# A change to a kernel

A Trainium2 kernel in raw Bass. Each change is traced through the code before it is run; then its result is given, and at the end why.

## The inputs

From the reference program:

~~~python
kernel_name = 'mk_adaln_d1_jaxref_r8_51a8cb'
~~~

The reference program's inputs, by name, type and shape:

~~~text
L0_attn_hidden_states: float32 [4, 256, 256]
L0_attn_w_k: float32 [512, 256]
L0_attn_w_v: float32 [512, 256]
L0_attn_w_lmk: float32 [32, 256]
L0_attn_w_q_retr: float32 [32, 256]
L0_attn_w_q: float32 [2048, 256]
L0_attn_w_o: float32 [256, 2048]
L0_attn_g_chunk_norm: float32 [256]
L0_attn_g_k_norm: float32 [128]
L0_attn_g_pre_retr: float32 [256]
L0_attn_g_q_retr: float32 [32]
L0_attn_g_lmk: float32 [32]
L0_attn_g_pre: float32 [256]
L0_attn_g_q_norm: float32 [128]
L0_ffn_gate_w: float32 [8, 256]
L0_ffn_w1: float32 [8, 256, 176]
L0_ffn_w2: float32 [8, 176, 256]
L0_ffn_w3: float32 [8, 256, 176]
L0_ffn_sw1: float32 [256, 176]
L0_ffn_sw2: float32 [176, 256]
L0_ffn_sw3: float32 [256, 176]
L0_c: float32 [4, 256]
L0_wmod: float32 [256, 1536]
~~~

## The kernel

This version passes the check below. Parts that the changes do not touch are left out, as marked.

~~~python
from contextlib import ExitStack
import concourse.bass as bass
from concourse import mybir
F32 = mybir.dt.float32
F32R = mybir.dt.float32r
I32 = mybir.dt.int32
ALU = mybir.AluOpType
ACT = mybir.ActivationFunctionType
AX = mybir.AxisListType.X
P = 128
B = 4
L = 256
D = 256
KF = D // P
NT = L // P
# ... lines 16 to 19 left out
S = 32
# ... lines 21 to 30 left out
POOL_CONSTS = 29
# ... lines 32 to 35 left out
S_STEPS = 15
# ... lines 37 to 64 left out
def build(nc, x, xT, wq, wk, wv, wr, wl, wo, gains_d, gains_hd, gains_rd, gateT, cT, wmod, wffn, out):
    with ExitStack() as top:
        def sem(name):
            return top.enter_context(nc.semaphore(name))
        def sb(name, shape, dt=F32, ctx=top):
            return ctx.enter_context(nc.sbuf_tensor(name, shape, dt))
        ps = top.enter_context(nc.psum_tensor("banks", [P, 8, 512], F32))
        SA, SB = 2, 3
        R0, R1, R2 = 4, 5, 6
        OB = 7
# ... lines 75 to 85 left out
        statv = sb("statv", [P, KF, 2])
# ... lines 87 to 100 left out
        sq_all = sb("sq_all", [P, B, KF, L])
# ... lines 102 to 138 left out
        ld_x0, ld_x, ld_xT, ld_gain, ld_c, ld_mod_a, ld_mod_b, ld_k, ld_v, ld_q0, ld_q1, ld_o, ld_gate = (
            sem(n) for n in ("ld_x0", "ld_x", "ld_xT", "ld_gain", "ld_c", "ld_mod_a", "ld_mod_b", "ld_k", "ld_v", "ld_q0", "ld_q1", "ld_o",
# ... lines 141 to 143 left out
        pool_const, gains_ready, silu_steps, mod_product, mod_steps, bank_init, xn_steps = (
            sem(n) for n in ("pool_const", "gains_ready", "silu_steps", "mod_product", "mod_steps", "bank_init", "xn_steps"))
        wk_scaled, wv_scaled, wq_scaled_a, wq_scaled_v = (sem(n) for n in ("wk_scaled", "wv_scaled", "wq_scaled_a", "wq_scaled_v"))
        hT_prod, h_ready, h0_taken, hsq_ready, base_ready, stat_prod, rows_prod, s_steps = (
            sem(n) for n in ("hT_prod", "h_ready", "h0_taken", "hsq_ready", "base_ready", "stat_prod", "rows_prod", "s_steps"))
# ... lines 149 to 153 left out
        pe_retr = steps("pe_retr", ["lmean", "qrT", "scores"])
# ... lines 155 to 191 left out
        ring = [("R", v_kv, "rraw"), ("K0", a_kv, "ksq0"), ("K1", a_kv, "ksq1"), ("tx", v_x2, "xn1"), ("th", v_x2, "h1"),
                ("lmean", v_kv, "lsum"), ("qa0", a_q, "qa0"), ("qb0", a_q, "qb0"), ("qa1", a_q, "qa1"), ("ss0", v_q, "ss0"),
                ("qb1", a_q, "qb1"), ("qrT", v_retr, "lmkT"), ("tg", a_gate, "tanh"), ("kTa", a_kT, "a"), ("kTb", a_kT, "b"),
                ("ss1", v_q, "ss1"), ("qa2", a_q, "qa2"), ("qb2", a_q, "qb2"), ("scores", v_retr, "masked"), ("qa3", a_q, "qa3"),
# ... lines 196 to 199 left out
        def bank(name):
            return ps[:, ring_bank(name), :]
# ... lines 202 to 204 left out
        def _(sp):
# ... lines 206 to 214 left out
            sp.dma_start(xn[:, NT:B * NT, :], x[1:B, :, :].rearrange("b (t p) d -> p (b t) d", p=P)).then_inc(ld_x, 16)
# ... lines 216 to 240 left out
        def _(pool):
# ... lines 242 to 244 left out
            def const(ins):
                nonlocal n
                ins.then_inc(pool_const, 1)
                n += 1
                pool.wait_ge(pool_const, n)
# ... lines 250 to 269 left out
            assert n == POOL_CONSTS, n
# ... lines 271 to 315 left out
            pool.wait_ge(h_ready, KF * B)
# ... lines 317 to 334 left out
        def _(act):
# ... lines 336 to 344 left out
            act.wait_ge(h_ready, KF)
            act.activation(hcur[:, :, :], hT[:, :, 0, :], ACT.Copy).then_inc(h0_taken, 1)
            def h_squares(b):
                act.activation(sq_all[:, b, :, :], hT[:, :, b, :], ACT.Square).then_inc(hsq_ready, 1)
            h_squares(0)
# ... lines 350 to 364 left out
            def queries(b, o, u, m):
                name = f"{'ab'[m]}{u}"
                act.wait_ge(*pe_q.at(b, f"q{name}", o))
                act.wait_ge(*(pe_q.at(b, f"ss{u - 2}", o) if u > 1 else pe_q.at(b, f"ss{u + 2}", o - 1)))
                act.wait_ge(*pe_qk.at(b * HKV, "B", (o - 1) * HKV + u))
                src = bank(f"q{name}")[:, 0:2 * TQ].rearrange("p (h i q) -> p i h q", h=2, q=S)
                act.activation(q_sq[:, u % 2, :, 2 * m:2 * m + 2, :], src, ACT.Square).then_inc(*a_q.does(f"sq{name}"))
                act.activation(qT[:, u, :, 2 * m:2 * m + 2, :], src, ACT.Copy).then_inc(*a_q.does(f"q{name}"))
            def keys_T(b, o):
                act.wait_ge(*pe_qk.at(b * HKV, "B", (o - 1) * HKV + 3))
                for n, name in enumerate("ab"):
                    act.wait_ge(*pe_kT.at(b, f"kT{name}", o))
                    act.activation(kT[:, 2 * n:2 * n + 2, :], bank(f"kT{name}").rearrange("p (g l) -> p g l", l=L)[:, :, 0:TQ],
                                   ACT.Copy, scale=gqk[:, 0:1]).then_inc(*a_kT.does(name))
# ... lines 379 to 388 left out
            def probs_T(b, u):
                act.wait_ge(*pe_pv.at(b * HKV, "1", u - 1))
                for n, (bk, rows, c0, c1) in enumerate(((R0, P, 3, 7), (R2, TQ - P, 7, 10), (R1, TQ - P, 0, 3))):
                    act.wait_ge(*pe_pt.at(b * HKV, str(n), u))
                    act.activation(pt[0:rows, c0:c1, :].rearrange("p c r -> p (c r)"), ps[0:rows, bk, 0:(c1 - c0) * P],
                                   ACT.Copy).then_inc(*a_pt.does(str(n)))
            def outputs(b, u):
                act.wait_ge(*pe_o.at(b * HKV, "o", u - 2))
                for n, (bk, i0, i1) in enumerate(((R0, 3, 7), (R1, 0, 3))):
                    act.wait_ge(*pe_pv.at(b * HKV, str(n), u))
                    act.activation(ao[:, u % 2, i0:i1, :, :].rearrange("p i h q -> p (i h q)"), ps[:, bk, 0:(i1 - i0) * P],
# ... lines 400 to 404 left out
            def iteration(b, head, tail_):
                probs_T(b, 0)
                exps(b, 1)
                outputs(b, 0)
                if head:
                    key_tiles(b, 1)
                probs_T(b, 1)
                exps(b, 2)
                outputs(b, 1)
                if head:
                    for u, m in ((0, 0), (0, 1), (1, 0), (1, 1)):
                        queries(b, 1, u, m)
                if tail_:
                    gate_scores(b, -1)
                probs_T(b, 2)
                exps(b, 3)
                outputs(b, 2)
                if head:
                    keys_T(b, 1)
                    for u, m in ((2, 0), (2, 1)):
                        queries(b, 1, u, m)
                    retrieval(b, 1)
                    for u, m in ((3, 0), (3, 1)):
                        queries(b, 1, u, m)
                probs_T(b, 3)
                if head:
                    exps(b, 4)
                outputs(b, 3)
                if head:
                    value_tiles(b, 1)
            key_tiles(0, 0)
# ... lines 436 to 441 stand in the diff
            act.wait_ge(ld_v, 16)
            for k in range(KF):
# ... lines 444 to 452 stand in the diff
            with act.Fori(1, B - 1) as b:
                iteration(b, True, True)
            def w_high(i, count):
                act.wait_ge(ld_w[i], count)
                act.activation(w_hi[:, i, :, :], w_raw[:, i, :, :], ACT.Copy).then_inc(*f_whi.does("w"))
            def gate(t, o, i, first=False):
                act.wait_ge(*f_pe_h.at(t, "h", o))
                if not first:
                    act.wait_ge(*f_dve.at(t, "a", o - 2))
                act.activation(f_th[:, i, :], ps[:, 2, :], ACT.Tanh, scale=0.5).then_inc(*f_act.does("th"))
                act.wait_ge(*f_dve.at(t, "g", o))
                if not first:
                    act.wait_ge(*f_pe_y.at(t, "y", o - 2))
                    act.wait_ge(*f_glo.at(t, "lo", o - 2))
                act.activation(f_g_hi[:, i, :], f_g[:, i, :], ACT.Copy).then_inc(*f_ghi.does("hi"))
            w_high(0, 16)
            w_high(1, 16)
            iteration(B - 1, False, True)
            gate(0, 0, 0, True)
            gate(0, 1, 1, True)
            gate_scores(B - 1, 0)
            gate(2, 0, 0)
            act.wait_ge(*f_pe_y.at(2, "y"))
            w_high(0, 32)
            gate(3, 0, 1)
            gate(4, 0, 0)
            act.wait_ge(*f_pe_y.at(3, "y"))
            w_high(1, 32)
# ... lines 481 to 491 left out
        def _(dve):
# ... lines 493 to 507 left out
            for bk in (R1, R2):
                dve.memset(ps[:, bk, :], 0.0).then_inc(bank_init, 1)
# ... lines 510 to 519 left out
            def x_stats(t0, t1):
                for t in range(t0, t1):
                    xstep(dve.bn_stats(bn6[:, t, :], xn[:, t, :]), wait=t == t1 - 1)
                for t in range(t0, t1):
                    xstep(dve.bn_aggr(mv[:, t, :], bn6[:, t, :]), wait=t == t1 - 1)
            def x_scale(t0, t1):
                xstep(dve.tensor_scalar(var[:, t0:t1], mv[:, t0:t1, 1], EPS, None, ALU.add))
                rsqrt(lambda _, ins: xstep(ins), rstd[:, t0:t1], var[:, t0:t1])
            def x_normalise(t0, t1):
                for t in range(t0, t1):
                    xstep(dve.tensor_scalar(xn[:, t, :], xn[:, t, :], mv[:, t, 0:1], rstd[:, t:t + 1], ALU.subtract, ALU.mult), wait=False)
                    xn_done[t] = n
            def h(b, bk):
                dve.wait_ge(hT_prod, b + 1)
                for k in range(KF):
                    dve.tensor_scalar(hT[:, k, b, :], ps[:, bk, k * L:(k + 1) * L], modT[:, b, 2 + k:3 + k], modT[:, b, k:k + 1],
                                      ALU.mult, ALU.add).then_inc(h_ready, 1)
# ... lines 537 to 540 left out
                m += 1
                dve.wait_ge(mod_steps, m)
            def mod_take(n0, n1):
                mod(dve.tensor_scalar(modT[:, :, n0:n1].rearrange("p b n -> p n b"),
                                      ps[:, OB, n0 * B:n1 * B].rearrange("p (n b) -> p n b", b=B), 0.5, None, ALU.mult))
            dve.wait_ge(ld_x0, 16)
            x_stats(0, NT)
            dve.wait_ge(ld_gain, 48)
            dve.tensor_tensor(g_att[:, :], gd[:, 0, :], gd[:, 1, :], ALU.mult).then_inc(gains_ready, 1)
            dve.tensor_tensor(g_retr[:, :], gd[:, 0, :], gd[:, 2, :], ALU.mult).then_inc(gains_ready, 1)
            dve.tensor_tensor(g_sq[:, :], gd[:, 0, :], gd[:, 0, :], ALU.mult).then_inc(gains_ready, 1)
            dve.scalar_tensor_tensor(out=gqk[:, :], in0=ghd[:, 0:1], scalar=float(HD) ** -0.5, in1=ghd[:, 1:2],
                                     op0=ALU.mult, op1=ALU.mult).then_inc(gains_ready, 1)
            dve.scalar_tensor_tensor(out=grl[:, :], in0=grd[:, 0:1], scalar=float(RD) ** -0.5, in1=grd[:, 1:2],
                                     op0=ALU.mult, op1=ALU.mult).then_inc(gains_ready, 1)
            dve.memset(statv[:, :, 0:1], EPS / D).then_inc(gains_ready, 1)
            dve.wait_ge(gains_ready, 6)
            dve.tensor_scalar(statv[:, :, 1], g_sq[:, :], 1.0 / D, EPS / D, ALU.mult, ALU.add).then_inc(gains_ready, 1)
            x_scale(0, NT)
            x_normalise(0, NT)
            dve.wait_ge(mod_product, 4)
            mod_take(0, 4)
            mod(dve.tensor_scalar(modT[:, :, 2:4], modT[:, :, 2:4], 1.0, None, ALU.add))
            assert m == MOD_A_STEPS, m
            h(0, 0)
            ns = 0
            def sstep(ins):
                nonlocal ns
                ins.then_inc(s_steps, 1)
# ... lines 570 to 576 stand in the diff
                sstep(dve.tensor_copy(v.rearrange("p (b t) -> p b t", t=NT), tok[:, b0:b1, 1, :]))
                sstep(dve.tensor_scalar(epsT[:, b0:b1, :], tok[:, b0:b1, 1, :], EPS, None, ALU.mult))
                rsqrt(lambda _, ins: sstep(ins), tscale[:, b0:b1, :].rearrange("p b t -> p (b t)"), v)
                dve.wait_ge(rows_prod, group + 1)
                sstep(dve.tensor_copy(qeps[:, b0:b1, :].rearrange("p b (t m) -> p m b t", t=NT),
                                      ps[:, bk, 64:64 + (b1 - b0) * C].rearrange("p (m b t) -> p m b t", b=b1 - b0, t=NT)))
                assert ns == S_STEPS * (group + 1), ns
            def modulations():
                dve.wait_ge(mod_product, 12)
                mod_take(4, 12)
                mod(dve.tensor_scalar(modT[:, :, 8:10], modT[:, :, 8:10], 1.0, None, ALU.add))
                for n0 in (4, 10):
                    seg = modT[:, :, n0:n0 + 2]
                    mod(dve.tensor_scalar(gsgn[:, :, :], seg, 0.0, 2.0, ALU.is_ge, ALU.mult))
                    mod(dve.scalar_tensor_tensor(out=gabs[:, :, :], in0=gsgn[:, :, :], scalar=-1.0, in1=seg, op0=ALU.add, op1=ALU.mult))
# ... lines 592 to 603 stand in the diff
                    for k in range(KF):
                        dve.scalar_tensor_tensor(out=x2T[:, k, b, :], in0=hT[:, k, b, :], scalar=modT[:, b, 4 + k:5 + k],
                                                 in1=x2T[:, k, b, :], op0=ALU.mult, op1=ALU.add).then_inc(base_ready, 1)
            def retrieval_raw(b, o):
                dve.wait_ge(*pe_kv.at(b, "R", o))
# ... lines 609 to 614 stand in the diff
                dve.wait_ge(*pe_retr.at(b, "lmean", o - 1))
                step(v_kv, b, o, "lmn", dve.tensor_tensor(lmn[:, :, :], rraw[:, :, RD:2 * RD], stok[:, :].unsqueeze(2).broadcast_to([P, NT, RD]), ALU.mult),
                     wait=False)
            def key_sums(b, o, t):
                dve.wait_ge(*a_kv.at(b, f"ksq{t}", o))
                step(v_kv, b, o, f"kss{t}", dve.tensor_reduce(kss[:, t, :], squares[:, :].rearrange("p (g d) -> p g d", d=HD), AX, ALU.add),
                     wait=t == 1)
            def norms(b, o):
                dve.wait_ge(*pe_retr.at(b, "lmean", o))
                step(v_kv, b, o, "lsum", dve.tensor_copy(lsum[:, :], bank("lmean")[0:C, 0:RD]))
                step(v_kv, b, o, "lsq", dve.tensor_tensor(lsq[:, :], lsum[:, :], lsum[:, :], ALU.mult))
                step(v_kv, b, o, "lss", dve.tensor_reduce(lss[:, :], lsq[:, :], AX, ALU.add))
                step(v_kv, b, o, "nvl", dve.tensor_scalar(nv[0:C, NV - 1:NV], lss[:, :], 1.0 / RD, EPS, ALU.mult, ALU.add), wait=False)
                eT = epsT[:, bass.ds(b + o, 1), :].rearrange("p o t -> p (o t)")
                nvk = nv[:, 0:NT * HKV].rearrange("p (t g) -> p t g", t=NT)
                step(v_kv, b, o, "nvk", dve.scalar_tensor_tensor(out=nvk, in0=kss[:, :, :], scalar=1.0 / HD,
                                                                 in1=eT.unsqueeze(2).broadcast_to([P, NT, HKV]), op0=ALU.mult, op1=ALU.add), wait=False)
                step(v_kv, b, o, "nvr", dve.scalar_tensor_tensor(out=nv[:, NT * HKV:NT * HKV + NT], in0=rss[:, :], scalar=1.0 / RD, in1=eT,
                                                                 op0=ALU.mult, op1=ALU.add))
                dve.wait_ge(*g_kn.at(b, "1", o - 1))
                rsqrt(lambda i, ins: step(v_kv, b, o, f"nr.{i}", ins), nr[:, :], nv[:, :])
                dve.wait_ge(*pe_retr.at(b, "qrT", o - 1))
                step(v_kv, b, o, "rqn", dve.tensor_tensor(rqn[:, :, :], rraw[:, :, 0:RD],
                                                          nr[:, NT * HKV:NT * HKV + NT].unsqueeze(2).broadcast_to([P, NT, RD]), ALU.mult), wait=False)
                step(v_kv, b, o, "lnorm", dve.tensor_scalar(lnorm[:, :], lsum[:, :], nr[0:C, NV - 1:NV], None, ALU.mult), wait=False)
            def retrieval_T(b, o):
                dve.wait_ge(*pe_retr.at(b, "qrT", o))
                dve.wait_ge(*pe_retr.at(b, "scores", o - 1))
                step(v_retr, b, o, "qrT", dve.tensor_copy(
                    qrT[:, :, :, :], bank("qrT")[0:RD, S:L].rearrange("p (i q) -> p i q", q=S).unsqueeze(2).broadcast_to([RD, NI, G, S])), wait=False)
                step(v_retr, b, o, "lmkT", dve.tensor_scalar(lmkT[:, :], bank("qrT")[0:RD, L:L + C], grl[:, 0:1], None, ALU.mult), wait=False)
            def retrieval_max(b, o):
                dve.wait_ge(*pe_retr.at(b, "scores", o))
                step(v_retr, b, o, "masked", dve.tensor_tensor(rsc[:, :, :], bank("scores")[:, 0:NI * C].rearrange("p (i c) -> p i c", c=C),
# ... lines 649 to 656 left out
            def query_sums(b, o, u):
                dve.wait_ge(*pe_q.at(b, f"ss{u}", o))
                step(v_q, b, o, f"ss{u}", dve.scalar_tensor_tensor(
                    out=qvar[:, u, :], in0=bank(f"ss{u}")[:, 0:NI], scalar=1.0 / HD,
                    in1=qeps[:, bass.ds(b + o, 1), 1:C].rearrange("p o i -> p (o i)"), op0=ALU.mult, op1=ALU.add), wait=u == HKV - 1)
# ... lines 662 to 665 left out
            def scores(b, u):
                for name, bk, p0, p1 in (("A", SA, 0, PAIRS_A), ("B", SB, PAIRS_A, NPAIR)):
                    dve.wait_ge(*pe_qk.at(b * HKV, name, u))
                    src = ps[:, bk, 0:(p1 - p0) * S].rearrange("p (n k) -> p n k", k=S)
                    step(v_sc, b * HKV, u, f"max{name}", dve.tensor_reduce(smax[:, u % 2, p0:p1], src, AX, ALU.max))
                    dve.wait_ge(*pe_pt.at(b * HKV, "2", u - 2))
                    step(v_sc, b * HKV, u, f"sub{name}", dve.tensor_tensor(
                        d_sc[:, u % 2, p0 * S:p1 * S].rearrange("p (n k) -> p n k", k=S), src,
                        smax[:, u % 2, p0:p1].unsqueeze(2).broadcast_to([P, p1 - p0, S]), ALU.subtract), wait=False)
# ... lines 675 to 682 left out
            def x2(b, o):
# ... lines 684 to 690 left out
                for k in range(KF):
                    step(v_x2, b, o, f"x{k}", dve.scalar_tensor_tensor(
                        out=x2cur[:, k, S:L], in0=ps[:, OB, k * TQ:(k + 1) * TQ], scalar=mod_out[:, k:k + 1],
# ... lines 694 to 721 left out
                def g(name, ins, wait=True):
                    step(v_gate, b, o, name, ins, wait)
                dve.wait_ge(*a_gate.at(b, "tanh", o))
                g("sc", dve.tensor_scalar(gsc[:, :, :], gth[:, :, :], 0.5, 0.5, ALU.mult, ALU.add))
                for n, (score, gm, gx, gs) in enumerate(((gsc, gm1, gx1, gs1), (gsc2, gm2, gx2, gs2)), 1):
                    if n == 2:
                        g("sc2", dve.scalar_tensor_tensor(out=gsc2[:, :, :], in0=gs1[:, :, :], scalar=-4.0, in1=gsc[:, :, :],
                                                          op0=ALU.mult, op1=ALU.add))
                    g(f"m{n}", dve.tensor_reduce(gm[:, :], score[:, :, :], AX, ALU.max))
                    g(f"e{n}", dve.tensor_tensor(gk1[:, :, :], score[:, :, :], bc(gm), ALU.is_equal))
                    g(f"k{n}", dve.tensor_tensor(gk2[:, :, :], gk1[:, :, :], rank[:, :, :], ALU.mult))
                    g(f"x{n}", dve.tensor_reduce(gx[:, :], gk2[:, :, :], AX, ALU.max))
                    g(f"s{n}", dve.tensor_tensor(gs[:, :, :], gk2[:, :, :], bc(gx), ALU.is_equal))
                g("den", dve.scalar_tensor_tensor(out=gden[:, :], in0=gm1[:, :], scalar=1e-20, in1=gm2[:, :], op0=ALU.add, op1=ALU.add))
                g("rec", dve.reciprocal(grec[:, :], gden[:, :]), wait=False)
                g("sel", dve.tensor_tensor(gs1[:, :, :], gs1[:, :, :], gs2[:, :, :], ALU.add))
                g("num", dve.tensor_tensor(gsc2[:, :, :], gsc[:, :, :], gs1[:, :, :], ALU.mult))
                g("c", dve.scalar_tensor_tensor(out=cfull[:, :, 0:E], in0=gsc2[:, :, :], scalar=0.5 * ROUTED, in1=bc(grec), op0=ALU.mult, op1=ALU.mult))
                g("hi", dve.tensor_copy(c_hi[:, :, :], cfull[:, :, :]))
                dve.wait_ge(*pe_tail.at(b, "cT", o - 1))
                g("pad", dve.tensor_copy(cpad[:, :, 0:E + 1], c_hi[:, :, :].bitcast(F32)), wait=False)
                g("lo", dve.tensor_tensor(cpad[:, :, 32:32 + E + 1], cfull[:, :, :], c_hi[:, :, :].bitcast(F32), ALU.subtract), wait=False)
            def gate_T(b, o):
                dve.wait_ge(*pe_tail.at(b, "cT", o))
                step(v_gate, b, o, "cT", dve.tensor_scalar(cw[:, bass.ds(b + o, 1), :].rearrange("p o l -> p (o l)"), bank("tc")[0:64, 0:L],
                                                           1.0, None, ALU.mult), wait=False)
            def iteration(b, head, tail_):
                if tail_:
                    x2(b, -1)
# ... lines 751 to 756 stand in the diff
                        key_sums(b, 1, t)
                if tail_:
                    x2_norm(b, -1)
                scores(b, 2)
                if tail_:
                    h2(b, -1)
                if head:
                    norms(b, 1)
                weights(b, 2)
                if head:
                    query_sums(b, 1, 0)
                    retrieval_T(b, 1)
                scores(b, 3)
                if tail_:
                    gate(b, -1)
                weights(b, 3)
                if head:
                    query_sums(b, 1, 1)
                    retrieval_max(b, 1)
                    query_sums(b, 1, 2)
                    retrieval_sum(b, 1)
                if tail_:
                    gate_T(b, -1)
                if head:
                    scores(b, 4)
                    query_sums(b, 1, 3)
                    query_norms(b, 1)
                    weights(b, 4)
            def w_low(j, o, i):
# ... lines 786 to 811 stand in the diff
                iteration(b, True, True)
            for j in range(2):
                w_low(j, 0, j)
            iteration(B - 1, False, True)
            def gated(t, o, i, first=False, cb=0):
                dve.wait_ge(*f_act.at(t, "th", o))
                step(f_dve, t, o, "a", dve.scalar_tensor_tensor(out=f_a[:, i, :], in0=f_th[:, i, :], scalar=1.0, in1=ps[:, 2, :],
                                                                op0=ALU.add, op1=ALU.mult))
                dve.wait_ge(*f_pe_h.at(t, "u", o))
                step(f_dve, t, o, "b", dve.tensor_tensor(f_a[:, i, :], f_a[:, i, :], ps[:, 3, :], ALU.mult))
                dve.wait_ge(*f_pe_h.at(t, "c", o))
                if not first:
                    dve.wait_ge(*f_glo.at(t, "lo", o - 2))
                    dve.wait_ge(*f_ghi.at(t, "hi", o - 2))
                step(f_dve, t, o, "g", dve.tensor_tensor(f_g[:, i, :], f_a[:, i, :], ps[:, cb, :], ALU.mult), wait=False)
            x2(B - 1, 0)
            x2_norm(B - 1, 0)
            gated(0, 0, 0, True, R2)
            h2(B - 1, 0)
            gated(0, 1, 1, True, R2)
            gate(B - 1, 0)
            gate_T(B - 1, 0)
            gated(2, 0, 0)
            w_low(2, 0, 0)
            gated(3, 0, 1)
            gated(4, 0, 0)
            w_low(3, 0, 1)
            gated(5, 0, 1)
            with dve.Fori(1, (NJ - 1) // 2) as n:
# ... lines 841 to 846 left out
            for n in range(KF * 2):
                k, half = n % 2, n // 2
                dve.wait_ge(*f_pe_y.at(2 * NJ - 2 + half, "y"))
                for b in (2 * half, 2 * half + 1):
                    dve.scalar_tensor_tensor(out=f_out[:, k, b, :], in0=ps[:, 4 + n, (b % 2) * L:(b % 2 + 1) * L],
                                             scalar=modT[:, b, 10 + k:11 + k], in1=x2T[:, k, b, :], op0=ALU.mult, op1=ALU.add)\
                       .then_inc(f_fin, 1)
        @block.tensor
        def _(pe):
            for st in (pe_kv, pe_v, pe_kT, pe_retr, pe_q, pe_tail, pe_qk, pe_pt, pe_pv, pe_o, f_pe_h, f_pe_y):
                st.start(pe)
            def product(out_, pairs, start=True, stop=True):
                for n, (w, m) in enumerate(pairs):
                    ins = pe.matmul(out_, w, m, start=start and n == 0, stop=stop and n == len(pairs) - 1,
                                    skip_group_check=True)
                return ins
            def split(w_hi_, w_lo_, m_hi, m_lo):
                return [(w_hi_, m_hi), (w_hi_, m_lo), (w_lo_, m_hi)]
            last = {}
            def take(name, b, o):
                bk = ring_bank(name)
                if bk in last:
                    st, b0, step_, o0 = last[bk]
                    pe.wait_ge(*st.at(b0, step_, o0))
                _, st, step_ = ring[ring_names.index(name)]
                last[bk] = (st, b, step_, o)
                return ps[:, bk, :]
            def mod_products(n0, n1):
                for n in range(n0, n1):
                    product(ps[:, OB, n * B:(n + 1) * B], [(wmod_sb[:, k, n * P:(n + 1) * P], silu_c[:, k, :]) for k in range(KF)])\
                        .then_inc(mod_product, 1)
            def h_transposes(b, bk):
                pe.wait_ge(xn_steps, xn_done[b * NT + NT - 1])
                for k in range(KF):
# ... lines 881 to 893 stand in the diff
                for m in range(4):
                    c0 = 64 + m * (b1 - b0) * NT
                    ins = product(ps[:, bk, c0:c0 + (b1 - b0) * NT], [(pick[:, m, :], tok[:, b0:b1, 0, :])])
                ins.then_inc(rows_prod, 1)
            def idle(count):
                for _ in range(count):
                    pe.transpose(ps[:, R0, 0:P], ident[:, :], ident[:, :])
            pe.wait_ge(pool_const, 2)
            idle(WARM)
            pe.wait_ge(ld_mod_a, 16)
            pe.wait_ge(silu_steps, 2)
            mod_products(0, 4)
            idle(KEEP_WARM[0])
            h_transposes(0, 0)
            idle(KEEP_WARM[1])
            def project_kv(name, b, o, t, n0):
                bk = take(name, b, o)
                product(bk, [(hcur[:, k, t * P:(t + 1) * P], w_kv[:, k, n0:n0 + KVW]) for k in range(KF)])\
                    .then_inc(*(pe_kv if name[0] == "K" else pe_v).does(name))
            def retrieval(b, o):
                bk = take("R", b, o)
                if type(b) is int and b + o == 0:
                    pe.wait_ge(h0_taken, 1)
                else:
                    pe.wait_ge(*g_h.at(b, "h", o - 1))
                for t in range(NT):
                    ins = product(bk[:, t * 2 * RD:(t + 1) * 2 * RD], [(hcur[:, k, t * P:(t + 1) * P], w_kv[:, k, 2 * KVW:]) for k in range(KF)])
                ins.then_inc(*pe_kv.does("R"))
            def chunk_means(b, o):
                bk = take("lmean", b, o)
                pe.wait_ge(*v_kv.at(b, "lmn", o))
                product(bk[0:C, 0:RD], [(chunk_mean[:, t, :], lmn[:, t, :]) for t in range(NT)]).then_inc(*pe_retr.does("lmean"))
            def queries(b, o, u, m):
                bk = take(f"q{'ab'[m]}{u}", b, o)
                for hh in range(2):
                    h = u * G + 2 * m + hh
                    ins = product(bk[:, hh * TQ:(hh + 1) * TQ], [(w_q[:, k, h * HD:(h + 1) * HD], hcur[:, k, S:L]) for k in range(KF)])
                ins.then_inc(*pe_q.does(f"q{'ab'[m]}{u}"))
            def query_sums(b, o, u):
                bk = take(f"ss{u}", b, o)
                pe.wait_ge(*a_q.at(b, f"sqb{u}", o))
                for i in range(NI):
                    ins = product(bk[:, i:i + 1], [(q_sq[:, u % 2, i, :, :].rearrange("p h q -> p (h q)"), ones[:, :])])
                ins.then_inc(*pe_q.does(f"ss{u}"))
            def retrieval_T(b, o):
                bk = take("qrT", b, o)
                pe.wait_ge(*v_kv.at(b, "lnorm", o))
                for t in range(NT):
                    product(bk[0:RD, t * P:(t + 1) * P], [(rqn[:, t, :], ident[:, :])])
                product(bk[0:RD, L:L + C], [(lnorm[:, :], ident[0:C, 0:C])]).then_inc(*pe_retr.does("qrT"))
            def retrieval_scores(b, o):
                bk = take("scores", b, o)
                pe.wait_ge(*v_retr.at(b, "lmkT", o))
                for i in range(NI):
                    ins = product(bk[:, i * C:(i + 1) * C], [(qrT[:, i, :, :].rearrange("p h q -> p (h q)"), lmkT[:, :])])
                ins.then_inc(*pe_retr.does("scores"))
            def keys_T(b, o):
                for n, name in enumerate("ab"):
                    bk = take(f"kT{name}", b, o)
                    pe.wait_ge(*g_kn.at(b, "1", o))
                    for g in range(2):
                        for t, rows in ((0, P), (1, TQ - P)):
                            ins = pe.transpose(bk[:, g * L + t * P:g * L + t * P + rows],
                                               kraw[0:rows, t, (2 * n + g) * HD:(2 * n + g + 1) * HD], ident[0:rows, 0:rows])
                    ins.then_inc(*pe_kT.does(f"kT{name}"))
            def scores(b, u):
                o = u // HKV
                pe.wait_ge(*a_q.at(b, f"qb{u % HKV}", o))
                pe.wait_ge(*a_kT.at(b, "b", o))
                for name, bk, blocks in (("A", SA, BANK_A), ("B", SB, BANK_B)):
                    pe.wait_ge(*v_sc.at(b * HKV, f"sub{name}", u - 1))
                    for i in blocks:
                        c0 = (PAIR0[i] - PAIR0[blocks[0]]) * S
                        ins = product(ps[:, bk, c0:c0 + i * S], [(qT[:, u % HKV, i - 1, :, :].rearrange("p h q -> p (h q)"), kT[:, u % HKV, 0:i * S])])
                    ins.then_inc(*pe_qk.does(name))
            def transposes(b, u):
                pe.wait_ge(*g_pr.at(b * HKV, "p", u))
                pe.wait_ge(*v_w.at(b * HKV, "prob", u))
                for n, (bk, blocks, k0, (st, last_)) in enumerate((
                        (R0, range(4, 8), 0, (a_ao, "0")), (R2, range(5, 8), P, (a_pt, "1")), (R1, range(1, 4), 0, (a_ao, "1")))):
                    pe.wait_ge(*st.at(b * HKV, last_, u - 1))
                    for m, i in enumerate(blocks):
                        rows = min(P, i * S - k0)
                        c0 = PAIR0[i] * S + k0
                        ins = pe.transpose(ps[0:rows, bk, m * P:(m + 1) * P], d_sc[:, u % 2, c0:c0 + rows], ident[:, :])
                    ins.then_inc(*pe_pt.does(str(n)))
            def values(b, u):
# ... lines 981 to 983 left out
                product(ps[:, R0, :], [(v_sb[:, 0, d], pt[:, 3:7, :].rearrange("p c r -> p (c r)"))], stop=False)
                for m in range(3):
                    r = (m + 1) * S
                    ins = product(ps[:, R0, (m + 1) * P:(m + 2) * P], [(v_sb[0:r, 1, d], pt[0:r, 7 + m, :])], start=False)
                ins.then_inc(*pe_pv.does("0"))
                for m in range(3):
                    r = (m + 1) * S
                    ins = product(ps[:, R1, m * P:(m + 1) * P], [(v_sb[0:r, 0, d], pt[0:r, m, :])])
                ins.then_inc(*pe_pv.does("1"))
            def project(b, u):
# ... lines 994 to 996 left out
                for hh in range(G):
                    h = u * G + hh
                    for f in range(KF):
                        ins = product(ps[:, OB, f * TQ:(f + 1) * TQ], [(w_o[:, h, f * P:(f + 1) * P], ao[:, u % 2, :, hh, :])],
# ... lines 1001 to 1016 left out
            def tail_gate(b, o):
                bk = take("tg", b, o)
                pe.wait_ge(*v_x2.at(b, "h1", o))
                for t in range(NT):
                    ins = product(bk[:, t * E:(t + 1) * E], [(h2cur[:, k, t * P:(t + 1) * P], gate_sb[:, k, :]) for k in range(KF)])
                ins.then_inc(*pe_tail.does("gate"))
            def tail_c(b, o):
                bk = take("tc", b, o)
                pe.wait_ge(*v_gate.at(b, "lo", o))
                for t in range(NT):
                    ins = product(bk[0:64, t * P:(t + 1) * P], [(cpad[:, t, :], ident[:, :])])
                ins.then_inc(*pe_tail.does("cT"))
            def iteration(b, head, tail_):
                scores(b, 1)
# ... lines 1031 to 1039 left out
                scores(b, 2)
# ... lines 1041 to 1045 left out
                if head:
                    chunk_means(b, 1)
                    queries(b, 1, 0, 0)
                    queries(b, 1, 0, 1)
                    queries(b, 1, 1, 0)
                    query_sums(b, 1, 0)
                    queries(b, 1, 1, 1)
                    retrieval_T(b, 1)
                scores(b, 3)
                if tail_:
                    tail_gate(b, -1)
                transposes(b, 2)
                project(b, 1)
                values(b, 2)
                if head:
                    keys_T(b, 1)
                    query_sums(b, 1, 1)
                    queries(b, 1, 2, 0)
                    queries(b, 1, 2, 1)
                    retrieval_scores(b, 1)
                    queries(b, 1, 3, 0)
                    query_sums(b, 1, 2)
                    queries(b, 1, 3, 1)
                if tail_:
                    tail_c(b, -1)
                if head:
                    scores(b, 4)
                    query_sums(b, 1, 3)
                transposes(b, 3)
                project(b, 2)
                values(b, 3)
                if head:
                    project_kv("V0", b, 1, 0, KVW)
                    project_kv("V1", b, 1, 1, KVW)
                project(b, 3)
# ... lines 1081 to 1087 stand in the diff
            project_kv("K1", 0, 0, 1, 0)
            pe.wait_ge(wq_scaled_a, 1)
            pe.wait_ge(wq_scaled_v, 1)
            idle(KEEP_WARM[2])
            queries(0, 0, 0, 0)
            queries(0, 0, 0, 1)
            queries(0, 0, 1, 0)
# ... lines 1095 to 1131 stand in the diff
            for name in ("V0", "V1"):
                assert ring[ring_names.index(name)][1:] == (last[ring_bank(name)][0], last[ring_bank(name)][2])
            with pe.Fori(1, B - 1) as b:
                for bk in last:
                    last[bk] = (last[bk][0], b, last[bk][2], 0)
                iteration(b, True, True)
            for bk in last:
                last[bk] = (last[bk][0], B - 1, last[bk][2], 0)
            iteration(B - 1, False, True)
            def hidden(j, t, o, half, i, cb=0):
                pe.wait_ge(*f_whi.at(j, "w"))
                pe.wait_ge(*f_wlo.at(j, "w"))
                xh, xl = (a[:, :, 2 * half:2 * half + 2, :].rearrange("p k b l -> p k (b l)") for a in (f_x_hi, f_x_lo))
                for name, bk, w0, step_ in (("h", 2, 0, "a"), ("u", 3, 2, "b")):
                    pe.wait_ge(*f_dve.at(t, step_, o - 1))
                    product(ps[:, bk, :], [x_ for k in range(KF) for x_ in split(
                        w_hi[:, i, w0 + k, :], w_lo[:, i, w0 + k, :], xh[:, k, :], xl[:, k, :])]).then_inc(*f_pe_h.does(name))
                pe.wait_ge(*f_dve.at(t, "g", o - 1))
                product(ps[:, cb, :], [(w_hi[0:64, i, 6, :], cw[:, 2 * half:2 * half + 2, :].rearrange("p b l -> p (b l)"))])\
                    .then_inc(*f_pe_h.does("c"))
            def down(t, o, half, i, first=False, buf=None):
                buf = half if buf is None else buf
                pe.wait_ge(*f_ghi.at(t, "hi", o))
                pe.wait_ge(*f_glo.at(t, "lo", o))
                for f in range(KF):
                    ins = product(ps[:, 4 + 2 * half + f, :], split(w_hi[:, i, 4 + f, :], w_lo[:, i, 4 + f, :],
                                                                    f_g_hi[:, buf, :], f_g_lo[:, buf, :]), start=first)
                ins.then_inc(*f_pe_y.does("y"))
            pe.wait_ge(*g_keep.at(1, "lo"))
# ... lines 1161 to 1223 left out
~~~

## The check

Each version is built for the chip and then run in the instruction-level simulator with its race detector on. The run must end, and the outputs must be finite and agree with the reference within bounds. A version can fail by a data race, a semaphore race, a deadlock, NaN or inf, wrong values, a read of memory that it has not written, or a refusal by the build. The simulator fills memory that was never written with NaN and refuses most reads of bytes that still belong to an earlier tile.

## Change 1, to the kernel above

~~~diff
--- before.py
+++ after.py
@@ -436,6 +436,9 @@
             for u, m in ((0, 0), (0, 1), (1, 0), (1, 1)):
                 queries(0, 0, u, m)
             queries(0, 0, 2, 0)
+            for b in range(1, B):
+                act.wait_ge(h_ready, KF * (b + 1))
+                h_squares(b)
             retrieval(0, 0)
             queries(0, 0, 2, 1)
             keys_T(0, 0)
@@ -444,9 +447,6 @@
                 act.activation(w_kv[:, k, KVW:2 * KVW], w_kv[:, k, KVW:2 * KVW], ACT.Copy, scale=g_att[:, k:k + 1]).then_inc(wv_scaled, 1)
             for u, m in ((3, 0), (3, 1)):
                 queries(0, 0, u, m)
-            act.wait_ge(h_ready, KF * B)
-            for b in range(1, B):
-                h_squares(b)
             exps(0, 0)
             value_tiles(0, 0)
             iteration(0, True, False)
@@ -570,7 +570,7 @@
                 ns += 1
                 dve.wait_ge(s_steps, ns)
             def token_stats(b0, b1, bk, group):
-                dve.wait_ge(stat_prod, group + 1)
+                dve.wait_ge(stat_prod, b1)
                 sstep(dve.tensor_scalar(tok[:, b0:b1, :, :], ps[:, bk, 0:(b1 - b0) * 2 * NT].rearrange("p (b t s) -> p b s t", t=NT, s=2),
                                         EPS * EPS, None, ALU.add))
                 v = var[:, b0 * NT:b1 * NT]
@@ -592,12 +592,8 @@
                     mod(dve.tensor_scalar(gabs[:, :, :], gabs[:, :, :], 0.25, None, ALU.max))
                     mod(dve.scalar_tensor_tensor(out=seg, in0=gsgn[:, :, :], scalar=-1.0, in1=gabs[:, :, :], op0=ALU.add, op1=ALU.mult))
                 assert m == MOD_STEPS, m
-            dve.wait_ge(ld_x, 16)
-            x_stats(NT, B * NT)
             dve.wait_ge(ld_q0, 16)
             dve.tensor_scalar(w_q[:, 0, :], w_q[:, 0, :], gd[:, 0, 0:1], None, ALU.mult).then_inc(wq_scaled_v, 1)
-            token_stats(0, 1, SB, 0)
-            dve.wait_ge(pool_const, POOL_CONSTS)
             def residual():
                 dve.wait_ge(ld_xT, 16)
                 for b in range(B):
@@ -609,6 +605,7 @@
                 step(v_kv, b, o, "rraw", dve.tensor_copy(rraw[:, :, :], bank("R")[:, 0:NT * 2 * RD].rearrange("p (t r) -> p t r", t=NT)))
                 step(v_kv, b, o, "rsq", dve.tensor_tensor(rsq[:, :, :], rraw[:, :, 0:RD], rraw[:, :, 0:RD], ALU.mult))
                 step(v_kv, b, o, "rss", dve.tensor_reduce(rss[:, :], rsq[:, :, :], AX, ALU.add), wait=False)
+            def landmark_scale(b, o):
                 dve.wait_ge(*a_v.at(b, "v1", o - 1))
                 step(v_kv, b, o, "stok", dve.tensor_scalar(stok[:, :], tscale[:, bass.ds(b + o, 1), :].rearrange("p o t -> p (o t)"),
                                                            1.0, None, ALU.mult))
@@ -751,6 +748,7 @@
                 scores(b, 1)
                 if head:
                     retrieval_raw(b, 1)
+                    landmark_scale(b, 1)
                 weights(b, 1)
                 if head:
                     for t in range(NT):
@@ -786,26 +784,31 @@
                 dve.wait_ge(*f_whi.at(j, "w", o))
                 dve.tensor_tensor(w_lo[:, i, :, :], w_raw[:, i, 0:NW - 1, :], w_hi[:, i, 0:NW - 1, :].bitcast(F32), ALU.subtract)\
                    .then_inc(*f_wlo.does("w"))
+            dve.wait_ge(pool_const, POOL_CONSTS)
             retrieval_raw(0, 0)
+            token_stats(0, 1, SB, 0)
+            landmark_scale(0, 0)
             for t in range(NT):
                 key_sums(0, 0, t)
+            dve.wait_ge(ld_x, 16)
+            x_stats(NT, B * NT)
             norms(0, 0)
             query_sums(0, 0, 0)
+            x_scale(NT, B * NT)
             retrieval_T(0, 0)
+            x_normalise(NT, B * NT)
             query_sums(0, 0, 1)
+            for b in range(1, B):
+                h(b, R0 + b - 1)
             retrieval_max(0, 0)
-            x_scale(NT, B * NT)
             retrieval_sum(0, 0)
             query_sums(0, 0, 2)
-            modulations()
-            x_normalise(NT, B * NT)
+            token_stats(1, B, SA, 1)
             scores(0, 0)
             query_sums(0, 0, 3)
             query_norms(0, 0)
-            for b in range(1, B):
-                h(b, R0 + b - 1)
             weights(0, 0)
-            token_stats(1, B, OB, 1)
+            modulations()
             iteration(0, True, False)
             residual()
             with dve.Fori(1, B - 1) as b:
@@ -881,13 +884,11 @@
                     for t in range(NT):
                         ins = pe.transpose(ps[:, bk, k * L + t * P:k * L + (t + 1) * P], xn[:, b * NT + t, k * P:(k + 1) * P], ident[:, :])
                 ins.then_inc(hT_prod, 1)
-            def token_sums(b0, b1, bk):
-                pe.wait_ge(hsq_ready, b1)
+            def token_sums(b, bk, c0):
+                pe.wait_ge(hsq_ready, b + 1)
                 pe.wait_ge(gains_ready, GAINS)
-                for b in range(b0, b1):
-                    for t in range(NT):
-                        c0 = ((b - b0) * NT + t) * 2
-                        ins = product(ps[:, bk, c0:c0 + 2], [(sq_all[:, b, k, t * P:(t + 1) * P], statv[:, k, :]) for k in range(KF)])
+                for t in range(NT):
+                    ins = product(ps[:, bk, c0 + 2 * t:c0 + 2 * t + 2], [(sq_all[:, b, k, t * P:(t + 1) * P], statv[:, k, :]) for k in range(KF)])
                 ins.then_inc(stat_prod, 1)
             def token_rows(b0, b1, bk, group):
                 pe.wait_ge(s_steps, S_STEPS * group + 1)
@@ -1081,7 +1082,7 @@
             pe.wait_ge(wk_scaled, 3 * KF)
             pe.wait_ge(h_ready, KF)
             retrieval(0, 0)
-            token_sums(0, 1, SB)
+            token_sums(0, SB, 0)
             pe.wait_ge(pool_const, POOL_CONSTS)
             project_kv("K0", 0, 0, 0, 0)
             token_rows(0, 1, SB, 0)
@@ -1095,37 +1096,35 @@
             chunk_means(0, 0)
             query_sums(0, 0, 0)
             queries(0, 0, 1, 1)
+            pe.wait_ge(bank_init, 2)
+            retrieval_T(0, 0)
+            query_sums(0, 0, 1)
+            for b in range(1, B):
+                h_transposes(b, R0 + b - 1)
+            queries(0, 0, 2, 0)
+            token_sums(1, SA, 0)
+            retrieval_scores(0, 0)
+            queries(0, 0, 2, 1)
+            token_sums(2, SA, 2 * NT)
+            keys_T(0, 0)
+            queries(0, 0, 3, 0)
+            token_sums(3, SA, 4 * NT)
+            query_sums(0, 0, 2)
+            queries(0, 0, 3, 1)
+            token_rows(1, B, SA, 1)
+            pe.wait_ge(s_steps, 2 * S_STEPS)
+            scores(0, 0)
             pe.wait_ge(mod_steps, 1)
             pe.wait_ge(ld_mod_b, 16)
             mod_products(4, 6)
-            retrieval_T(0, 0)
-            query_sums(0, 0, 1)
-            queries(0, 0, 2, 0)
-            mod_products(6, 7)
-            retrieval_scores(0, 0)
-            queries(0, 0, 2, 1)
-            mod_products(7, 10)
-            keys_T(0, 0)
-            queries(0, 0, 3, 0)
-            mod_products(10, 12)
-            query_sums(0, 0, 2)
-            queries(0, 0, 3, 1)
-            pe.wait_ge(s_steps, S_STEPS)
-            scores(0, 0)
             query_sums(0, 0, 3)
-            for b in range(1, B):
-                if b == 2:
-                    pe.wait_ge(bank_init, 2)
-                h_transposes(b, R0 + b - 1)
             pe.wait_ge(wv_scaled, KF)
             project_kv("V0", 0, 0, 0, KVW)
+            mod_products(6, 9)
             project_kv("V1", 0, 0, 1, KVW)
+            mod_products(9, 12)
+            pe.wait_ge(h_ready, KF * B)
             pe.wait_ge(mod_steps, MOD_A_STEPS + 1)
-            token_sums(1, B, OB)
-            token_rows(1, B, OB, 1)
-            pe.wait_ge(h_ready, KF * B)
-            pe.wait_ge(s_steps, 2 * S_STEPS)
-            pe.wait_ge(bank_init, 2)
             pe.wait_ge(ld_o, 16)
             pe.wait_ge(ld_gate, 16)
             iteration(0, True, False)
~~~

### Trace

1. The diff, hunk by hunk.
 - ACT: `h_squares(1..3)` moves up, after `queries(0,0,2,0)`, with waits `h_ready >= KF*(b+1)` = 4, 6, 8. The block before `exps(0,0)` goes.
 - `token_stats` waits `stat_prod >= b1`.
 - DVE: the `ld_x` wait, `x_stats(2,8)`, `token_stats(0,1,SB,0)` and the `pool_const` wait move down.
 - `retrieval_raw` splits off `landmark_scale`. Both are called in `iteration`.
 - DVE prologue reordered: `h(1..3)` early, `token_stats(1,B,SA,1)` before `scores(0,0)`, `modulations()` last.
 - PE `token_sums` becomes one call per batch with column `c0`. The bank for group 1 becomes SA (2) instead of OB (7).
 - PE prologue reordered: `h_transposes` into banks 4, 5, 6 early, `mod_products(4..12)` late.

2. Count of `stat_prod`. PE calls `token_sums(0,SB,0)`, then batches 1, 2, 3, each with one `.then_inc(stat_prod, 1)`: values 1, 2, 3, 4. DVE waits `b1` = 1 for group 0 and 4 for group 1. Any other waiter on `stat_prod` would sit in left-out lines; none is printed. `sq_all` and `statv` are both allocated in the `top` stack, not in a reusable scope. The counts agree.

3. Columns. NT=2. Batch 1 writes SA columns 0:4, batch 2 starts at 2*NT=4 and writes 4:8, batch 3 starts at 8 and writes 8:12. DVE reads `0:(b1-b0)*2*NT` = 0:12 as (b t s), which is the same layout. `token_rows(1,B,SA,1)` writes 64 + m*6 for m=0..3, up to column 88. DVE reads `64:64+3*C`; with C = L/S = 8 that is 64:88. Each product pair begins with `start` and finishes before the next group opens, so the PSUM bank-wide clearing of written bits does no harm. The values hold.

4. Is bank SA free? The printed ring work uses `ring_bank`, whose definition is left out; the eight banks are named 2, 3, 4-6 and 7, so the ring has 0 and 1. SA's first other user is `scores(0,0)`, now behind `pe.wait_ge(s_steps, 2 * S_STEPS)` = 30. DVE's last SA read is step 30 of `token_stats` (`assert ns == S_STEPS*(group+1)`). It also covers SB's read, step 15. Between sums and rows, PE waits `s_steps >= 16`, DVE's first step of group 1, so its read of 0:12 is complete before PE writes the bank again. The later DVE read waits `rows_prod >= 2`. No two engines share the bank.

5. Banks R0..R2. `bank_init >= 2` is now waited before `retrieval_T`, hence before every transpose of batches 1 to 3. The DVE memsets come early in DVE's stream, so that wait is reachable. `h_transposes(b)` increments `hT_prod` after the last transpose and DVE's `h` waits b+1. The last idle writes into R0 precede on PE. Later writes to R0..R2 follow `pe.wait_ge(h_ready, KF * B)` = 8, which is still before `iteration(0,...)`. This closes.

6. Bank OB. `mod_take(0,4)` is the first mod step, and PE waits `mod_steps >= 1` before `mod_products(4,6)`. Products 4-5, 6-8 and 9-11 bring `mod_product` to 12. `mod_take(4,12)` waits 12 and is step MOD_A_STEPS+1, which PE awaits before `iteration`, where `project` writes OB. The removed OB token work takes its waits with it legitimately.

7. Does `h` still read valid `modT`? It reads columns 0:4, made by group A, before `modulations` touches 4:12. `residual()` still follows `modulations()`. `x_scale` writes `var[:,2:8]` with xstep waits, and `token_stats(1,B)` reuses the same columns after `x_normalise`. `token_stats(0,1)` uses 0:2, read last by the earlier `x_scale(0,NT)`. `x_stats(2,8)` still follows `ld_x >= 16`. `rstd` is complete before the intervening `retrieval_T`.

8. First-batch landmark data. `landmark_scale(0,0)` reads `tscale[0]` after `token_stats(0,1)`; `norms` reads `epsT[0]` and `query_sums` reads `qeps[0]` later. `sstep` waits each step. The v_kv order rraw, rsq, rss, stok, lmn is unchanged, so `at()` values hold; `rss`, not waited at once, is covered by the cumulative wait of stok. Its order in `iteration` is also the same.

9. Deadlock, early part. DVE: `retrieval_raw` needs PE's R, issued before `token_sums(0)`. `token_stats(0)` needs stat_prod 1, which needs `hsq_ready` 1 from ACT's `h_squares(0)`. PE then issues K0 and waits s_steps 1, given by DVE; rows_prod 1 returns. K1, the queries and `chunk_means` follow. DVE does key sums, `x_stats`, then `norms` on lmean. PE `query_sums(0)` takes its bank after lsum; `retrieval_T` waits lnorm. No ring forms.

10. Deadlock, middle. DVE: ss0, `x_scale`, `retrieval_T`, `x_normalise`, ss1, `h`. PE: `retrieval_T`, ss1, transposes (waiting `xn_done`, already issued by DVE ahead of ss1), qa2, `token_sums(1)` on hsq 2. ACT: through qa2, whose own wait is ss0, then h_ready 4, 6, 8, all given by DVE `h` without anything from ACT. So hsq reaches 4 before ACT `retrieval`. PE then issues `retrieval_scores`, DVE `retrieval_max` consumes it, and ACT goes on to qb2 and keys. The ring order among qa2, scores, qb2, kTa, kTb, qa3 is that of the old prologue.

11. Deadlock, late. PE: qa3, `token_sums(3)`, ss2, qb3, `token_rows` on s_steps 16. DVE: ss2, then `token_stats(1,B)` on stat_prod 4, already behind PE's ss2. It gives 16, gets rows_prod 2, reaches 30. PE scores. DVE `scores`, ss3, `query_norms`, `weights(0,0)`: these need PE ss3, which follows `mod_products(4,6)` with waits on mod step 1 and ld_mod_b only, and ACT exps, after queries 3. PE V0 and V1 wait ring consumers that precede `modulations`, which then gets 12 products. Pool lines between 271 and 315 are left out; the printed pool wait on `h_ready` 8 is met earlier than before.

12. Semaphore races: each altered semaphore has one incrementing engine and monotone waits. Operands keep their engines and memories; no allocation grows.

13. Forecast: no fault stands. The riskiest new access is the group-1 statistics in SA just ahead of `scores(0,0)`, closed by `pe.wait_ge(s_steps, 2 * S_STEPS)`. What remains is doubt about left-out pool and load lines.

Verdict before the run: it passes the check (chance of passing: 86 in 100).

### Result

The version passed the check.

## Why change 1 passed

A near version deadlocked:

~~~text
DeadlockException: Deadlock detected!
simulate(): machine quiescent with 29 timeline(s) still parked — deadlock:
  core 0 I-1365: parked on SemWait { wait: SyncWait { sync_type: semaphore, id: 138, ant_name: Some("pe_retr"), wait_mode: sem_ge_imm, wait_value: Some(5), wait_reg: None }, receive_overhead_ns: 11 }
  core 0 I-180: parked on SemWait { wait: SyncWait { sync_type: semaphore, id: 142, ant_name: Some("v_retr"), wait_mode: sem_ge_imm, wait_value: Some(14), wait_reg: None }, receive_overhead_ns: 8 }
[cut]
~~~

From that version to this one:

~~~diff
--- before.py
+++ after.py
@@ -1098,8 +1098,8 @@
             queries(0, 0, 1, 1)
             pe.wait_ge(bank_init, 2)
+            retrieval_T(0, 0)
+            query_sums(0, 0, 1)
             for b in range(1, B):
                 h_transposes(b, R0 + b - 1)
-            retrieval_T(0, 0)
-            query_sums(0, 0, 1)
             queries(0, 0, 2, 0)
             token_sums(1, SA, 0)
~~~

The easiest place to break was the crossing of `retrieval_T` and the x normalisation for batches 1 to 3. DVE runs `retrieval_T(0, 0)` before `x_normalise(NT, B * NT)`, and its `retrieval_T` opens with `dve.wait_ge(*pe_retr.at(b, "qrT", o))`. PE's `h_transposes` opens with `pe.wait_ge(xn_steps, xn_done[b * NT + NT - 1])`, which only that normalisation can meet for batches 1 to 3.

PE's line `retrieval_T(0, 0)` ahead of the `h_transposes` loop keeps this acyclic: PE gives `qrT`, DVE goes on to normalise, then PE transposes.

The near version put the loop first. PE then waited for normalised x while DVE waited for a `qrT` that stood behind PE's wait. The message shows I-1365 parked on `pe_retr` at 5, likely DVE's `qrT` wait: the steps are `lmean`, `qrT`, `scores`, and a start offset of 3, set in lines left out, would make batch 0's `qrT` 5. The wait on `v_retr` at 14 is likely downstream, its owner not printed. The PE wait on `xn_steps` is not in the cut message. The rule, that each engine's stream blocks at an unmet wait, comes from the code's order and the message.

On a chip. No chip run of this version is shown, and a pass in the simulator leaves that open.

The trace in hindsight. The forecast was right. Step 10 decided it: it set both streams side by side, with PE `retrieval_T` before the transposes and DVE `x_normalise` after its own. It did not say that swapping them closes a cycle, and step 13 called the SA statistics the riskiest access.

False in step 10: `h` "without anything from ACT". DVE's `h` follows `query_sums(0, 0, 1)`, whose PE product waits `a_q` at `sqb1`. That ACT work stands earlier in ACT's stream, so the conclusion survives.

Step 4's "so the ring has 0 and 1" and step 9's "takes its bank after lsum" rest on the left-out `ring_bank`. The pass settles, for the simulator, the doubts over left-out pool and load lines.

To carry over. When a prologue is reordered on two engines at once, write each engine's waits in order and check that every wait's producer stands before any wait that depends on the waiter, as with `qrT` and `xn_steps` here.
